# A change to a kernel

A Trainium2 kernel in raw Bass. Each change is traced through the code before it is run; then its result is given, and at the end why.

## The inputs

From the reference program:

~~~python
kernel_name = 'mk_seq_postln_d1_jaxref_r8_98d79b'
~~~

The reference program's inputs, by name, type and shape:

~~~text
L0_attn_x: float32 [1, 2048, 128]
L0_attn_Wq: float32 [128, 128]
L0_attn_Wk: float32 [128, 128]
L0_attn_Wv: float32 [128, 128]
L0_attn_u: float32 [16, 8]
L0_attn_v: float32 [16, 8]
L0_attn_Wo: float32 [128, 128]
L0_attn_bo: float32 [128]
L0_ffn_w_gate: float32 [352, 128]
L0_ffn_w_up: float32 [352, 128]
L0_ffn_w_down: float32 [128, 352]
~~~

## The kernel

This version passes the check below. Parts that the changes do not touch are left out, as marked.

~~~python
from contextlib import ExitStack
import numpy as np
import concourse.bass as bass
from concourse import mybir
ALU = mybir.AluOpType
ACT = mybir.ActivationFunctionType
AX = mybir.AxisListType
F32 = mybir.dt.float32
BF16 = mybir.dt.bfloat16
S, C, H = 2048, 128, 16
DK = C // H
T = S // 128
INNER = 352
SCALE = float(DK) ** -0.5
NEG = -1.0e30
LN_EPS = 1e-5
COMBOS = 6
TYPE_ROWS = COMBOS * DK
SCORE_ROWS = 2 * TYPE_ROWS
SHIFT_ROW = SCORE_ROWS
STACK_ROWS = SHIFT_ROW + 2
Q_RUNS = [(0, 0, 3), (3, 1, 2), (5, 2, 1)]
K_RUNS = [(0, 3), (3, 2), (5, 1)]
STACK_DMAS = 4 * len(Q_RUNS) + 2 * len(K_RUNS)
RING = 3
STEPS = T + 1
LEAD = STEPS + 2
ALL_STEPS = H * STEPS
BODY = RING * STEPS
TURNS = 4
SLOTS = 2
STRIP_DIAGONAL = 128
ECOLS = 512
def constants():
# ... lines 35 to 38 left out
    turn = np.stack([np.concatenate([sin, sin]), np.concatenate([cos, -cos])]).astype(np.float32)
    def key_rows(at):
        whole = np.concatenate([np.cos(at * w[:, None]), np.sin(at * w[:, None])]).astype(np.float32)
        parts, left = [], whole
        for _ in range(3):
            parts.append(left.astype(bf))
            left = left - parts[-1].astype(np.float32)
        return np.concatenate([parts[p] for _, n in K_RUNS for p in range(n)] + [np.ones((2, S), bf)])
# ... lines 47 to 56 left out
QU, RA, KK = range(3)
MIDS_C = 2.0 ** 22 + 1
HALF_GRID = 1.5 * 2.0 ** 22
TIE_DOWN = 1.0 - 2.0 ** -22
BLK = 16
CH = [(0, 128), (128, 128), (256, 96)]
W_COLS = 2 * 3 * 128 + INNER
def blocks(ap):
    return ap.rearrange("p (n b) -> p n b", b=BLK)
def wide(ap, n):
    shape = list(ap.shape)
    return ap.rearrange("p (n o) -> p n o", o=1).to_broadcast([shape[0], shape[1], n])
class Fp4:
    def __init__(self, sb, name, width):
        nb = width // BLK
        self.top = sb(name + "_top", [128, nb], F32)
        self.scl = sb(name + "_scl", [128, nb], F32)
        self.inv = sb(name + "_inv", [128, nb], F32)
        self.a = sb(name + "_a", [128, width], F32)
        self.low = sb(name + "_low", [128, width], F32)
        self.high = sb(name + "_high", [128, width], F32)
        self.ss = sb(name + "_ss", [128, width], F32)
    def dve(self, dve, link, dst, mag, scaled, signed, signed_count, ready):
        link(dve.tensor_reduce(self.top[:], blocks(mag), AX.X, ALU.max))
        dve.tensor_scalar(self.scl[:], self.top[:], 1.0 / 6.0, 1e-12, ALU.mult, ALU.max).then_inc(scaled[0], 1)
        dve.wait_ge(*scaled)
        link(dve.reciprocal(self.inv[:], self.scl[:]))
        link(dve.tensor_scalar(self.inv[:], self.inv[:], TIE_DOWN, None, ALU.mult))
        link(dve.tensor_tensor(blocks(self.a[:]), blocks(mag), wide(self.inv[:], BLK), ALU.mult))
        link(dve.tensor_scalar(self.low[:], self.a[:], 1.0, HALF_GRID, ALU.min, ALU.add))
        link(dve.tensor_scalar(self.a[:], self.a[:], 1.0, None, ALU.max))
        link(dve.scalar_tensor_tensor(self.high[:], self.a[:], MIDS_C, self.a[:], ALU.mult, ALU.subtract))
        link(dve.scalar_tensor_tensor(self.high[:], self.a[:], MIDS_C, self.high[:], ALU.mult, ALU.subtract))
        link(dve.scalar_tensor_tensor(self.a[:], self.low[:], HALF_GRID + 1, self.high[:], ALU.subtract, ALU.add))
        dve.wait_ge(signed, signed_count)
        dve.tensor_tensor(dst, self.a[:], self.ss[:], ALU.mult).then_inc(ready, 1)
    def pool(self, pool, sgn, scaled, scaled_count, signed):
        pool.wait_ge(scaled, scaled_count)
        pool.tensor_tensor(blocks(self.ss[:]), blocks(sgn), wide(self.scl[:], BLK), ALU.mult).then_inc(signed, 1)
def load_stack(sp, kind, part, rows, qst, kst, r, loaded):
    for v in range(2):
        if kind == KK:
            for first, n in K_RUNS:
                at = first * DK
                sp.dma_start(kst[at:at + n * DK, r, v, :], part[KK, 0:n, rows, 0:S]).then_inc(loaded, 16)
        else:
            ahead = v if kind == RA else 0
            for first, p, n in Q_RUNS:
                at = (TYPE_ROWS if kind == RA else 0) + first * DK
                src = part[kind, p, rows, ahead:ahead + S].rearrange("(o d) s -> o d s", o=1) \
                    .to_broadcast([n, DK, S])
                sp.dma_start(qst[at:at + n * DK, r, v, :], src).then_inc(loaded, 16)
def program(nc, a, out):
    part = nc.dram_tensor("parts", (3, 3, 128, S + 1), BF16, kind="Internal").ap()
    with ExitStack() as ctx:
        def sb(name, shape, dt, scope=ctx):
            return scope.enter_context(nc.sbuf_tensor(name, shape, dt))
        def sem(name):
            return ctx.enter_context(nc.semaphore(name))
        banks = ctx.enter_context(nc.psum_tensor("banks", [128, 8, 512], F32))
# ... lines 117 to 121 left out
        xb = sb("xb", [128, T, C], F32)
# ... lines 123 to 125 left out
        wdT = sb("wdT", [128, 3, 128], F32)
# ... lines 127 to 155 left out
        with ExitStack() as pre:
            def sbp(name, shape, dt):
                return sb(name, shape, dt, pre)
# ... lines 159 to 167 left out
            with nc.Block() as block:
                @block.sync
                def _(sp):
# ... lines 171 to 183 left out
                    for c in range(4):
                        for n in (KK, QU, RA):
                            at = slice(512 * c, 512 * c + 512 + (c == 3 and n == RA))
                            sp.wait_ge(lo_done[n], c + 1 + (n == RA))
                            sp.dma_start(part[n, :, :, at].rearrange("k p s -> p k s"),
                                         prt[:, n, :, at]).then_inc(parts_out[n], 16)
                    for n in (KK, QU, RA):
                        sp.wait_ge(parts_out[n], 64)
# ... lines 192 to 194 left out
                    def by_token(t):
                        if t >= 2:
                            pe.wait_ge(nat_taken, t - 1)
                        pe.matmul(banks[:, 6 + t % 2, 0:256], xT[:, 128 * t:128 * t + 128], w1[:],
                                  start=True, stop=True)
                        pe.matmul(banks[:, 6 + t % 2, 256:512], xT[:, 128 * t + 1:128 * t + 129], w2[:],
                                  start=True, stop=True).then_inc(nat_done, 1)
# ... lines 202 to 218 left out
                def _(act):
# ... lines 220 to 234 left out
                    def by_token(t):
                        act.wait_ge(nat_done, t + 1)
                        act.copy(nat[:, t, :], banks[:, 6 + t % 2, :]).then_inc(nat_taken, 1)
                    for c in range(4):
                        at = slice(512 * c, 512 * c + 512)
                        act.wait_ge(proj_done, 3 * c + 3)
                        if c >= 2:
                            act.wait_ge(res_done[KK], c - 1)
                        act.copy(val[:, KK, c % 2, :], banks[:, 3 * (c % 2) + 2, :]).then_inc(whole[KK], 1)
                        for n in (KK, QU, RA):
                            act.wait_ge(whole[n], c + 1)
                            act.copy(prt[:, n, 0, at], val[:, n, c % 2, :]).then_inc(hi_done[n], 1)
                        for n in (KK, QU, RA):
                            act.wait_ge(res_done[n], c + 1)
                            act.copy(prt[:, n, 1, at], res[:, n, :]).then_inc(mid_done[n], 1)
                        if c >= 1:
                            by_token(2 * c - 2)
# ... lines 252 to 296 left out
def attention(nc, ctx, a, out, banks, masks, eye32, nat, z, nshift, xb, part, xb_in, borow, wguT, wdT,
              o_raw, zprod, qst, kst, stack_in, urow, strip, no_next, in_rest, fixed_in, until_finish):
    eye, m_pb = masks[:, 0, :], masks[:, 1, :]
    def sb(name, shape, dt, scope=ctx):
        return scope.enter_context(nc.sbuf_tensor(name, shape, dt))
    def sem(name):
        return ctx.enter_context(nc.semaphore(name))
    def slot(n):
        return banks[:, 2 * (n % SLOTS):2 * (n % SLOTS) + 2, :].rearrange("p b c -> p (b c)")
    def piece(n):
        return banks[:, 4 + n % 3, :]
# ... lines 308 to 334 left out
    def max_event(P, half):
        return 2 * P + half + 2 * max(0, (P - 1 + half) // STEPS)
    def shift_event(h):
        return 2 * STEPS * (h + 1) + 2 * h + (h < H - 1)
    EVENTS = 2 * STEPS + 2
    MASKS = 2 * T + 8
    def mask_event(G):
        return MASKS * (G // STEPS) + min(2 * (G % STEPS) + 2, 2 * T) + 8 * (G % STEPS == T)
    with ExitStack() as att:
# ... lines 344 to 355 left out
        def val(k, first, per_head):
            return first if k is None else first + k * (RING * per_head)
        def turn_val(k, first, per_turn):
            return first if k is None else first + k * per_turn
        def head(k, h):
            return h if k is None else h + k * RING
        with nc.Block() as block:
            @block.sync
            def _(sp):
                def load(k, h):
                    r = h % RING
                    hh = head(k, h)
                    rows = bass.ds(hh * DK, DK) if k is not None else slice(h * DK, h * DK + DK)
                    if h >= RING:
                        sp.wait_ge(score_ready, val(k, 4 * STEPS * (h - RING + 1), 4 * STEPS))
                    for kind in (KK, QU, RA):
                        load_stack(sp, kind, part, rows, qst, kst, r, stack_in[r])
                def shift(k, h):
                    r = h % RING
                    sp.wait_ge(max_taken, val(k, shift_event(h) + 1 + (h == H - 1), EVENTS))
                    for v in range(2):
                        sp.dma_start(qst[SHIFT_ROW:SHIFT_ROW + 2, r, v, :], shT[:]).then_inc(shift_in[r], 16)
# ... lines 378 to 389 left out
            def _(pe):
                def max_shift(k, P):
                    h = P // STEPS
                    e = shift_event(h - 1)
                    pe.wait_ge(max_parts, val(k, 4 * h, 4))
                    pe.wait_ge(max_taken, val(k, e - 1, EVENTS))
                    pe.transpose(slot(e)[0:32, 0:64].bitcast(BF16), nhl[:].rearrange("p k t -> p (k t)"), eye) \
                        .then_inc(max_ready, 2)
                def max_pass(k, P, half):
# ... lines 399 to 406 left out
                    for b in range(2):
# ... lines 408 to 419 left out
                        else:
                            todo = []
                            for x in range(4):
                                q = slice(j0 + 128 * x, j0 + 128 * x + 128)
                                todo.append((o[:, 128 * x:128 * x + 128], qst[0:SCORE_ROWS, r, 1, q],
                                             kst[0:SCORE_ROWS, r, 1, q]))
# ... lines 426 to 431 left out
                def scores(k, G, x):
                    h, jb = G // STEPS, G % STEPS
                    r = h % RING
                    if jb == 0 and x == 0:
                        pe.wait_ge(shift_in[r], turn_val(k, 32 * (h // RING + 1), 32))
                    n = 4 * G + x
# ... lines 438 to 441 left out
                    if jb < T:
                        cut = min(max(128 * jb - i0, 0), 512)
                        j = slice(128 * jb, 128 * jb + 128)
                        todo = []
                        if cut > 0:
                            todo.append((o[:, 0:cut], kst[0:STACK_ROWS, r, 1, j],
                                         qst[0:STACK_ROWS, r, 1, i0:i0 + cut]))
                        if cut < 512:
                            todo.append((o[:, cut:512], kst[0:STACK_ROWS, r, 0, j],
                                         qst[0:STACK_ROWS, r, 0, i0 + cut:i0 + 512]))
                    else:
                        todo = []
                        for y in range(4):
                            q = slice(i0 + 128 * y, i0 + 128 * y + 128)
                            todo.append((o[:, 128 * y:128 * y + 128], kst[0:STACK_ROWS, r, 1, q],
                                         qst[0:STACK_ROWS, r, 1, q]))
# ... lines 458 to 461 left out
                def values(k, G):
# ... lines 463 to 470 left out
                    if jb < T:
                        for x in range(4):
                            ins = pe.matmul(pv_bank[32 * x:32 * x + 32, :], vst[:, r, jb, :], et[:, g, x, :],
                                            start=(jb == 0), stop=False, skip_group_check=True)
                    else:
                        for y in range(4):
                            for x in range(4):
                                c = slice(128 * y, 128 * y + 128)
                                ins = pe.matmul(pv_bank[32 * x:32 * x + 32, c], vst[:, r, 4 * x + y, :],
                                                et[:, g, x, c], start=False, stop=(y == 3),
                                                skip_group_check=True)
                    ins.then_inc(pv_done, 1)
                def step(k, G):
                    P = G + LEAD
                    going = P < ALL_STEPS or k is not None
                    scores(k, G, 0)
                    if going:
                        max_pass(k, P, 0)
                    scores(k, G, 1)
                    scores(k, G, 2)
                    shifting = P % STEPS == 0 and P <= ALL_STEPS
                    if going and not shifting:
                        max_pass(k, P, 1)
                    scores(k, G, 3)
                    if shifting:
                        max_shift(k, P)
                    if G >= 1:
                        values(k, G - 1)
                    if going and shifting:
                        max_pass(k, P, 1)
                pe.wait_ge(fixed_in, 16 * RING)
# ... lines 502 to 513 left out
                for m in range(2):
                    for c in range(3):
                        at = (3 * m + c) * 128
                        pe.transpose(banks[:, m, 128 * c:128 * c + 128], w_mag[:, at:at + 128], eye32[:])
                for c, (r0, n) in enumerate(CH):
                    ins = pe.transpose(banks[0:n, 2, 128 * c:128 * c + 128],
# ... lines 520 to 523 left out
            def _(act):
                def step(k, G):
                    g = G % RING
                    if G >= RING or k is not None:
                        act.wait_ge(pv_done, val(k, G - RING + 1, STEPS))
                    for x in range(4):
                        n = 4 * G + x
                        act.wait_ge(score_ready, val(k, n + 1, 4 * STEPS))
                        act.activation(et[:, g, x, :], piece(n), ACT.Exp, scale=SCALE).then_inc(exp_done, 1)
                act.wait_ge(w_pad, 1)
                for m, w in enumerate(("L0_ffn_w_gate", "L0_ffn_w_up")):
                    for c, (r0, n) in enumerate(CH):
                        at = (3 * m + c) * 128
                        act.dma_start(w_sgn[0:n, at:at + 128], a[w][r0:r0 + n, :]).then_inc(w_in, 16)
                act.dma_start(w_sgn[:, 768:W_COLS], a["L0_ffn_w_down"]).then_inc(w_in, 16)
                act.wait_ge(w_in, 112)
# ... lines 540 to 549 left out
                act.wait_ge(w_T, 1)
                act.copy(wguT[:, 0, :], banks[:, 0, 0:384])
                act.copy(wguT[:, 1, :], banks[:, 1, 0:384])
                act.copy(wdT[:, 0:2, :], banks[:, 2, 0:256].rearrange("p (c n) -> p c n", c=2))
                act.copy(wdT[0:96, 2, :], banks[0:96, 2, 256:384])
            @block.vector
            def _(dve):
                def shift_parts(k, h):
                    hh = slice(h, h + 1) if k is None else bass.ds(head(k, h), 1)
                    zh = z[:, hh, :].rearrange("p o t -> p (o t)")
                    dve.wait_ge(max_taken, val(k, max_event(STEPS * h + STEPS - 1, 1) + 1, EVENTS))
                    dve.wait_ge(max_plain, val(k, (T + 1) * (h + 1) + 1, T + 1))
                    dve.tensor_reduce(m1[:, 0, :], mx[:].rearrange("p k t -> p t k"), AX.X, ALU.max) \
                        .then_inc(max_parts, 1)
                    dve.wait_ge(max_parts, val(k, 4 * h + 1, 4))
                    dve.tensor_tensor(m1[:, 1, :], m1[:, 0, :], zh, ALU.max).then_inc(max_parts, 1)
                    dve.wait_ge(max_parts, val(k, 4 * h + 2, 4))
                    if h >= 1:
# ... lines 568 to 572 left out
                def max_step(k, P):
                    h, t = P // STEPS, P % STEPS
                    if t == 0 and h >= 1:
                        e = shift_event(h - 1)
                        dve.wait_ge(max_ready, val(k, e + 2, EVENTS))
                        if h >= 2:
                            dve.wait_ge(shift_in[(h - 2) % RING], turn_val(k, 32 * ((h - 2) // RING + 1), 32))
                        dve.tensor_copy(shT[:], slot(e)[0:32, 0:64].bitcast(BF16)).then_inc(max_taken, 2)
                        hh = slice(h - 1, h) if k is None else bass.ds(head(k, h - 1), 1)
                        dve.wait_ge(max_parts, val(k, 4 * h, 4))
                        dve.tensor_tensor(nshift[:, hh, :].rearrange("p o t -> p (o t)"), nhl[:, 0, :], nhl[:, 1, :],
                                          ALU.add).then_inc(shift_kept, 1)
                    if P >= ALL_STEPS and k is None:
                        return
                    for half in range(2):
                        e = max_event(P, half)
                        dve.wait_ge(max_ready, val(k, e + 1, EVENTS))
                        if t < T and half in (t // 8, (t + 1) // 8):
                            d = 128 * t - 1024 * half
                            plain, rest = (slice(0, d), slice(d, 1024)) if d > 0 else (slice(512, 1024), slice(0, 512))
                            dve.tensor_reduce(mx[:, 3 + half, t:t + 1], slot(e)[:, plain], AX.X, ALU.max) \
                                .then_inc(max_plain, 1)
                            at = STRIP_DIAGONAL - d
                            dve.tensor_tensor_reduce(out=masked_scores[:, half, rest], in0=slot(e)[:, rest],
                                                     in1=strip[:, at + rest.start:at + rest.stop], scale=1.0,
                                                     scalar=-3.0e38, op0=ALU.add, op1=ALU.max,
                                                     accum_out=mx[:, half, t:t + 1]).then_inc(max_taken, 1)
                        elif t < T:
                            dve.tensor_reduce(mx[:, half, t:t + 1], slot(e), AX.X, ALU.max).then_inc(max_taken, 1)
                        else:
                            dve.tensor_reduce(mx[:, 2, 8 * half:8 * half + 8],
                                              slot(e).rearrange("p (n c) -> p n c", c=128),
                                              AX.X, ALU.max).then_inc(max_taken, 1)
                    if t == T:
                        shift_parts(k, h)
                def step(k, G):
                    if G % STEPS == 1 and G > STEPS:
                        h = G // STEPS - 1
                        hh = slice(h, h + 1) if k is None else bass.ds(head(k, h), 1)
                        dve.wait_ge(pv_done, val(k, STEPS * (h + 1), STEPS))
                        dve.tensor_copy(o_raw[:, hh, :].rearrange("p o c -> p (o c)"), pv_bank) \
                            .then_inc(pv_free, 1)
                    if G + LEAD <= ALL_STEPS or k is not None:
                        max_step(k, G + LEAD)
                dve.memset(mx[:], -3.0e38).then_inc(max_plain, 1)
# ... lines 618 to 639 left out
                def link(ins):
                    done[0] += 1
                    ins.then_inc(w_chain, 1)
                    dve.wait_ge(w_chain, done[0])
# ... lines 644 to 648 left out
            def _(pool):
# ... lines 650 to 655 left out
                def stage(k, h):
                    at = slice(C + h * DK, C + h * DK + DK) if k is None else \
                        bass.ds(head(k, h) * DK + C, DK)
                    pool.tensor_copy(vst[:, h % RING, :, 0:DK], nat[:, :, at]).then_inc(v_staged, 1)
                def step(k, G):
                    h, jb = G // STEPS, G % STEPS
                    e = et[:, G % RING, :, :].rearrange("p x c -> p (x c)")
                    if jb < T:
                        pool.wait_ge(exp_done, val(k, 4 * G + jb // 4 + 1, 4 * STEPS))
                        cell = e[0:1, 128 * jb - 1:128 * jb] if jb > 0 else spare[:]
                        pool.tensor_tensor(cell, zeros[0:1, 0:1], zeros[0:1, 0:1], ALU.add).then_inc(masked, 1)
                        tile = e[:, 128 * jb:128 * jb + 128]
                        pool.affine_select(tile, tile, [[1, 128]], ALU.is_ge, 0.0, base=0, channel_multiplier=-1) \
                            .then_inc(masked, 1)
                    else:
                        for x in range(4):
                            four = et[:, G % RING, x, :].rearrange("p (n c) -> p n c", n=4)
# ... lines 673 to 675 left out
                            pool.affine_select(four[:, :, 0:127], four[:, :, 0:127], [[0, 4], [-1, 127]],
                                               ALU.is_ge, 0.0, base=-2, channel_multiplier=1).then_inc(masked, 1)
                    if jb == 5 and (h + 2 < H or k is not None):
                        pool.wait_ge(pv_done, val(k, STEPS * h + 1, STEPS))
                        stage(k, h + 2)
# ... lines 681 to 687 left out
                pool.wait_ge(xb_in, 32)
                pool.tensor_tensor(xb[:], xb[:], borow[:].rearrange("p (o c) -> p o c", o=1)
                                   .to_broadcast([128, T, C]), ALU.add)
                step(None, 0)
# ... lines 692 to 698 left out
    until_finish.close()
    finish(nc, ctx, a, out, banks, eye32, nat, z, nshift, xb, o_raw, wguT, wdT)
BT = 4
NB = T // BT
def finish(nc, ctx, a, out, banks, eye32, nat, z, nshift, xb, o_raw, wguT, wdT):
    def sb(name, shape, dt):
        return ctx.enter_context(nc.sbuf_tensor(name, shape, dt))
    def sem(name):
        return ctx.enter_context(nc.semaphore(name))
    BC = BT * C
    HI = 2 * INNER
    wo = sb("wo", [128, C], F32)
    half = sb("half", [128, BT], F32)
    o_nat = sb("o_nat", [128, T, H, DK + 1], F32)
    ez = sb("ez", [128, H, T], F32)
    zs = sb("zs", [128, H, T], F32)
    rden = sb("rden", [128, T, H], F32)
    zv = sb("zv", [128, 2, BT, H, DK], F32)
    att = sb("att", [128, 2, BC], F32)
    attT = sb("attT", [128, 2, BC], F32)
    x1 = sb("x1", [128, 4, BC], F32)
    x_mag = sb("x_mag", [128, BC], F32)
    x_sgn = sb("x_sgn", [128, BC], F32)
    xq = sb("xq", [128, 2, BC], F32)
    xqT = sb("xqT", [128, 2, BC], F32)
    gate = sb("gate", [128, 2, INNER], F32)
    hid = sb("hid", [128, 2, HI], F32)
    h_mag = sb("h_mag", [128, 2, HI], F32)
    h_sgn = sb("h_sgn", [128, 2, HI], F32)
    hq = sb("hq", [128, 2, HI], F32)
    hqT = sb("hqT", [128, 2, BT, 3, 128], F32)
    yo = sb("yo", [128, 2, BC], F32)
    x_fp4 = Fp4(sb, "x_fp4", BC)
    h_fp4 = Fp4(sb, "h_fp4", HI)
    y = [sb(f"y{n}", [128, BC], F32) for n in range(2)]
    square = sb("square", [128, 2, BC], F32)
    total = [sb(f"total{n}", [128, BT], F32) for n in range(2)]
    nmean = [sb(f"nmean{n}", [128, BT], F32) for n in range(2)]
    var = [sb(f"var{n}", [128, BT], F32) for n in range(2)]
    rstd = [sb(f"rstd{n}", [128, BT], F32) for n in range(2)]
    wo_in = sem("wo_in")
    half_set = sem("half_set")
    o_T = sem("o_T")
    o_even = sem("o_even")
    o_odd = sem("o_odd")
    zs_done = sem("zs_done")
    ez_done = sem("ez_done")
    zv_done = sem("zv_done")
    att_done = sem("att_done")
    att_T = sem("att_T")
    att_copied = sem("att_copied")
    wo_done = sem("wo_done")
    summed = [sem(f"summed{n}") for n in range(2)]
    squared = [sem(f"squared{n}") for n in range(2)]
    veps_done = [sem(f"veps_done{n}") for n in range(2)]
    rstd_done = [sem(f"rstd_done{n}") for n in range(2)]
    bank5_read = sem("bank5_read")
    x1_done = sem("x1_done")
    x_parts = sem("x_parts")
    x_scaled = sem("x_scaled")
    x_signed = sem("x_signed")
    xq_done = sem("xq_done")
    xq_T = sem("xq_T")
    xq_copied = sem("xq_copied")
    gu_done = sem("gu_done")
    gate_done = sem("gate_done")
    hid_done = sem("hid_done")
    h_parts = sem("h_parts")
    h_scaled = sem("h_scaled")
    h_signed = sem("h_signed")
    hq_done = sem("hq_done")
    hq_T = sem("hq_T")
    hq_copied = sem("hq_copied")
    down_done = sem("down_done")
    yo_done = sem("yo_done")
    stored = [sem("stored_0"), sem("stored_1")]
    chain = sem("dve_chain")
    x_out = out.rearrange("b (n t p) c -> (b n) p t c", p=128, t=BT)
    def tiles(ap):
        return ap.rearrange("p (t c) -> p t c", t=BT)
    def o_view(h):
        return banks[:, h % 4, :].rearrange("p (c q d) -> p q c d", c=4, q=4)[:, :, :, 0:DK + 1]
    def o_dst(h):
        return o_nat[:, :, h, :].rearrange("p (q c) d -> p q c d", q=4)
    ORDER = ((1, "hidden0"), (2, "down_b"), (1, "silu1"), (1, "quant_h0"), (2, "down"), (0, "wo"), (1, "hidden1"), (0, "norm1"), (2, "norm2_out"), (-1, "attend"), (0, "norm1_out"), (0, "quant_x"), (0, "silu0"), (1, "down_a"), (1, "quant_h1"))
    def run(stages):
        for s in range(-1, NB + 2):
            for lag, name in ORDER:
                b = s - lag
                if 0 <= b < NB and name in stages:
                    stages[name](b)
    with nc.Block() as block:
        @block.sync
        def _(sp):
            sp.dma_start(wo[:], a["L0_attn_Wo"]).then_inc(wo_in, 16)
            def store(b):
                sp.wait_ge(yo_done, b + 1)
                sp.dma_start(x_out[b], tiles(yo[:, b % 2, :])).then_inc(stored[b % 2], 16)
            run({"norm2_out": store})
            for n in range(2):
                sp.wait_ge(stored[n], 16 * (NB // 2))
        @block.tensor
        def _(pe):
            for h in range(H):
                if h >= 4:
                    pe.wait_ge(o_even if h % 2 == 0 else o_odd, h // 2 - 1)
                for c in range(4):
                    ins = pe.transpose(banks[:, h % 4, 128 * c:128 * c + 128],
                                       o_raw[:, h, 128 * c:128 * c + 128], eye32[:])
                ins.then_inc(o_T, 1)
            pe.wait_ge(o_even, H // 2)
            pe.wait_ge(o_odd, H // 2)
            pe.wait_ge(wo_in, 16)
            def attend(b):
                p = b % 2
                pe.wait_ge(att_done, b + 1)
                if b == 1:
                    pe.wait_ge(att_copied, 1)
                elif b >= 2:
                    pe.wait_ge(xq_copied, b - 1)
                for i in range(BT):
                    c = slice(C * i, C * i + C)
                    ins = pe.transpose(banks[:, 4, c], att[:, p, c], eye32[:])
                ins.then_inc(att_T, 1)
            def out_product(b):
                p = b % 2
                pe.wait_ge(att_copied, b + 1)
                if b >= 1:
                    pe.wait_ge(bank5_read, max(b, 2 * b - 1))
                for i in range(BT):
                    c = slice(C * i, C * i + C)
                    ins = pe.matmul(banks[:, 5, c], attT[:, p, c], wo[:], start=True, stop=True)
                ins.then_inc(wo_done, 1)
            def quant_x(b):
                p = b % 2
                pe.wait_ge(xq_done, b + 1)
                pe.wait_ge(att_copied, min(b + 2, NB))
                for i in range(BT):
                    c = slice(C * i, C * i + C)
                    ins = pe.transpose(banks[:, 4, c], xq[:, p, c], eye32[:])
                ins.then_inc(xq_T, 1)
            def gate_up(b, hf):
                pe.wait_ge(xq_copied, b + 1)
                for i in (2 * hf, 2 * hf + 1):
                    t = BT * b + i
                    if t >= 2:
                        pe.wait_ge(hid_done, t - 1)
                    for m in range(2):
                        ins = pe.matmul(banks[:, 2 * (t % 2) + m, 0:INNER], xqT[:, b % 2, C * i:C * i + C],
                                        wguT[:, m, 0:INNER], start=True, stop=True)
                    ins.then_inc(gu_done, 1)
            def quant_h(b, hf):
                n = 2 * b + hf
                pe.wait_ge(hq_done, n + 1)
                if n >= 1:
                    pe.wait_ge(hq_copied, n)
                for i in range(2):
                    for c, (r0, w) in enumerate(CH):
                        bank, at = (6, 256 * i + 128 * c) if c < 2 else (7, 128 * i)
                        ins = pe.transpose(banks[0:w, bank, at:at + 128],
                                           hq[:, n % 2, INNER * i + r0:INNER * i + r0 + w], eye32[:])
                ins.then_inc(hq_T, 1)
            def down(b, hf):
                pe.wait_ge(hq_copied, 2 * b + hf + 1)
                if hf == 0:
                    pe.wait_ge(bank5_read, min(2 * b + 2, NB + b))
                for i in (2 * hf, 2 * hf + 1):
                    for c, (r0, w) in enumerate(CH):
                        ins = pe.matmul(banks[:, 5, C * i:C * i + C], hqT[0:w, b % 2, i, c, :], wdT[0:w, c, :],
                                        start=(c == 0), stop=(c == 2))
                if hf == 1:
                    ins.then_inc(down_done, 1)
            run({"attend": attend, "wo": out_product, "quant_x": quant_x,
                 "down_a": lambda b: down(b, 0), "down_b": lambda b: down(b, 1),
                 "silu0": lambda b: gate_up(b, 0), "silu1": lambda b: gate_up(b, 1),
                 "quant_h0": lambda b: quant_h(b, 0), "quant_h1": lambda b: quant_h(b, 1)})
        @block.scalar
        def _(act):
            act.wait_ge(zs_done, 1)
            act.activation(ez[:], zs[:], ACT.Exp, scale=SCALE).then_inc(ez_done, 1)
            for h in range(0, H, 2):
                act.wait_ge(o_T, h + 1)
                act.copy(o_dst(h), o_view(h)).then_inc(o_even, 1)
            def attend(b):
                act.wait_ge(att_T, b + 1)
                act.copy(attT[:, b % 2, :], banks[:, 4, :]).then_inc(att_copied, 1)
            def silu(b, hf):
                for t in (BT * b + 2 * hf, BT * b + 2 * hf + 1):
                    act.wait_ge(gu_done, t + 1)
                    if t >= 2:
                        act.wait_ge(hid_done, t - 1)
                    act.activation(gate[:, t % 2, :], banks[:, 2 * (t % 2), 0:INNER], ACT.Silu) \
                        .then_inc(gate_done, 1)
            def parts(b, hf):
                n = 2 * b + hf
                act.wait_ge(hid_done, 2 * n + 2)
                if n >= 2:
                    act.wait_ge(h_signed, n - 1)
                    act.wait_ge(hq_done, n - 1)
                act.activation(h_mag[:, n % 2, :], hid[:, n % 2, :], ACT.Abs).then_inc(h_parts, 1)
                act.activation(h_sgn[:, n % 2, :], hid[:, n % 2, :], ACT.Sign).then_inc(h_parts, 1)
            def squares(n, b):
                act.wait_ge(summed[n], b + 1)
                if b >= 1:
                    act.wait_ge(rstd_done[n], b)
                for i in range(BT):
                    ins = act.activation(square[:, n, C * i:C * i + C], y[n][:, C * i:C * i + C], ACT.Square,
                                         bias=nmean[n][:, i:i + 1], accum_out=var[n][:, i:i + 1])
                ins.then_inc(squared[n], 1)
            def norm1_out(b):
                act.wait_ge(x1_done, b + 1)
                if b >= 1:
                    act.wait_ge(x_signed, b)
                    act.wait_ge(xq_done, b)
                act.activation(x_mag[:], x1[:, b, :], ACT.Abs).then_inc(x_parts, 1)
                act.activation(x_sgn[:], x1[:, b, :], ACT.Sign).then_inc(x_parts, 1)
            def quant_x(b):
                act.wait_ge(xq_T, b + 1)
                if b >= 2:
                    act.wait_ge(gu_done, BT * (b - 1))
                act.copy(xqT[:, b % 2, :], banks[:, 4, :]).then_inc(xq_copied, 1)
            def quant_h(b, hf):
                act.wait_ge(hq_T, 2 * b + hf + 1)
                if b >= 2:
                    act.wait_ge(down_done, b - 1)
                i = slice(2 * hf, 2 * hf + 2)
                act.copy(hqT[:, b % 2, i, 0:2, :], banks[:, 6, :].rearrange("p (i c n) -> p i c n", i=2, c=2))
                act.copy(hqT[0:96, b % 2, i, 2, :], banks[0:96, 7, 0:256].rearrange("p (i n) -> p i n", i=2)) \
                    .then_inc(hq_copied, 1)
            run({"attend": attend, "silu0": lambda b: silu(b, 0), "silu1": lambda b: silu(b, 1), "hidden0": lambda b: parts(b, 0),
                 "hidden1": lambda b: parts(b, 1), "norm1": lambda b: squares(0, b), "norm1_out": norm1_out,
                 "down": lambda b: squares(1, b), "quant_x": quant_x,
                 "quant_h0": lambda b: quant_h(b, 0), "quant_h1": lambda b: quant_h(b, 1)})
        @block.gpsimd
        def _(pool):
            pool.memset(half[:], -0.5).then_inc(half_set, 1)
            pool.wait_ge(half_set, 1)
            pool.wait_ge(ez_done, 1)
            def weigh_next(b):
                if b >= 2:
                    pool.wait_ge(att_done, b - 1)
                t = slice(BT * b, BT * b + BT)
                pool.tensor_tensor(zv[:, b % 2, :, :, :],
                                   nat[:, t, 3 * C:4 * C].rearrange("p t (h d) -> p t h d", h=H),
                                   ez[:, :, t].rearrange("p h (t o) -> p t h o", o=1)
                                   .to_broadcast([128, BT, H, DK]), ALU.mult).then_inc(zv_done, 1)
            weigh_next(0)
            weigh_next(1)
            def norm(n, b):
                pool.wait_ge(squared[n], b + 1)
                pool.tensor_scalar(var[n][:], var[n][:], 1.0 / C, LN_EPS, ALU.mult, ALU.add).then_inc(veps_done[n], 1)
                pool.wait_ge(veps_done[n], b + 1)
                if b >= 1:
                    pool.wait_ge(x1_done if n == 0 else yo_done, b)
                pool.tensor_tensor(rstd[n][:], var[n][:], half[:], ALU.pow).then_inc(rstd_done[n], 1)
            def norm1(b):
                norm(0, b)
                if b + 2 < NB:
                    weigh_next(b + 2)
            def quant_x(b):
                pool.wait_ge(x_parts, 2 * b + 2)
                if b >= 1:
                    pool.wait_ge(xq_done, b)
                x_fp4.pool(pool, x_sgn[:], x_scaled, b + 1, x_signed)
            def quant_h(b, hf):
                n = 2 * b + hf
                pool.wait_ge(h_parts, 2 * n + 2)
                if n >= 1:
                    pool.wait_ge(hq_done, n)
                h_fp4.pool(pool, h_sgn[:, n % 2, :], h_scaled, n + 1, h_signed)
            run({"norm1": norm1, "down": lambda b: norm(1, b), "quant_x": quant_x,
                 "quant_h0": lambda b: quant_h(b, 0), "quant_h1": lambda b: quant_h(b, 1)})
        @block.vector
        def _(dve):
            done = [0]
            def link(ins):
                done[0] += 1
                ins.then_inc(chain, 1)
                dve.wait_ge(chain, done[0])
            dve.tensor_tensor(zs[:], z[:], nshift[:], ALU.add).then_inc(zs_done, 1)
            for h in range(1, H, 2):
                dve.wait_ge(o_T, h + 1)
                dve.tensor_copy(o_dst(h), o_view(h)).then_inc(o_odd, 1)
            dve.wait_ge(ez_done, 1)
            dve.wait_ge(o_odd, H // 2)
            dve.wait_ge(o_even, H // 2)
            link(dve.tensor_tensor(rden[:], o_nat[:, :, :, DK:DK + 1].rearrange("p t h o -> p t (h o)"),
                                   ez[:].rearrange("p h t -> p t h"), ALU.add))
            link(dve.reciprocal(rden[:], rden[:]))
            def attend(b):
                p, t = b % 2, slice(BT * b, BT * b + BT)
                dve.wait_ge(zv_done, b + 1)
                link(dve.tensor_tensor(zv[:, p, :, :, :], zv[:, p, :, :, :], o_nat[:, t, :, 0:DK], ALU.add))
                if b >= 2:
                    dve.wait_ge(att_T, b - 1)
                dve.tensor_tensor(att[:, p, :].rearrange("p (t h d) -> p t h d", t=BT, h=H), zv[:, p, :, :, :],
                                  rden[:, t, :].rearrange("p t (h e) -> p t h e", e=1)
                                  .to_broadcast([128, BT, H, DK]), ALU.mult).then_inc(att_done, 1)
            def center(n, product, residual):
                for i in range(BT):
                    c = slice(C * i, C * i + C)
                    ins = dve.tensor_tensor_reduce(out=y[n][:, c], in0=product[:, c], in1=residual[:, i, :], scale=1.0,
                                                   scalar=0.0, op0=ALU.add, op1=ALU.add, accum_out=total[n][:, i:i + 1])
                ins.then_inc(bank5_read, 1)
                uses[0] += 1
                dve.wait_ge(bank5_read, uses[0])
                dve.tensor_scalar(nmean[n][:], total[n][:], -1.0 / C, None, ALU.mult).then_inc(summed[n], 1)
            def scaled(dst, n, ready):
                for i in range(BT):
                    c = slice(C * i, C * i + C)
                    ins = dve.tensor_scalar(dst[:, c], y[n][:, c], nmean[n][:, i:i + 1], rstd[n][:, i:i + 1],
                                            ALU.add, ALU.mult)
                ins.then_inc(ready, 1)
            uses = [0]
            def norm1(b):
                dve.wait_ge(wo_done, b + 1)
                if b >= 1:
                    dve.wait_ge(x1_done, b)
                center(0, banks[:, 5, :], xb[:, BT * b:BT * b + BT, :])
            def norm1_out(b):
                dve.wait_ge(rstd_done[0], b + 1)
                scaled(x1[:, b, :], 0, x1_done)
            def down(b):
                dve.wait_ge(down_done, b + 1)
                if b >= 1:
                    dve.wait_ge(yo_done, b)
                center(1, banks[:, 5, :], tiles(x1[:, b, :]))
            def norm2_out(b):
                dve.wait_ge(rstd_done[1], b + 1)
                if b >= 2:
                    dve.wait_ge(stored[b % 2], 16 * (b // 2))
                scaled(yo[:, b % 2, :], 1, yo_done)
            def quant_x(b):
                dve.wait_ge(x_parts, 2 * b + 2)
                if b >= 2:
                    dve.wait_ge(xq_T, b - 1)
                x_fp4.dve(dve, link, xq[:, b % 2, :], x_mag[:], (x_scaled, b + 1), x_signed, b + 1, xq_done)
            def hidden(b, hf):
                for t in (BT * b + 2 * hf, BT * b + 2 * hf + 1):
                    dve.wait_ge(gate_done, t + 1)
                    if t % 2 == 0 and t >= 4:
                        dve.wait_ge(h_parts, t - 2)
                    dve.tensor_tensor(hid[:, (t // 2) % 2, INNER * (t % 2):INNER * (t % 2) + INNER],
                                      gate[:, t % 2, :], banks[:, 2 * (t % 2) + 1, 0:INNER], ALU.mult) \
                        .then_inc(hid_done, 1)
            def quant_h(b, hf):
                n = 2 * b + hf
                dve.wait_ge(h_parts, 2 * n + 2)
                if n >= 2:
                    dve.wait_ge(hq_T, n - 1)
                h_fp4.dve(dve, link, hq[:, n % 2, :], h_mag[:, n % 2, :], (h_scaled, n + 1), h_signed, n + 1,
                          hq_done)
            run({"attend": attend, "hidden0": lambda b: hidden(b, 0), "hidden1": lambda b: hidden(b, 1),
                 "norm1": norm1, "norm1_out": norm1_out, "down": down,
                 "quant_x": quant_x, "norm2_out": norm2_out,
                 "quant_h0": lambda b: quant_h(b, 0), "quant_h1": lambda b: quant_h(b, 1)})
_INS = ["L0_attn_x", "L0_attn_Wq", "L0_attn_Wk", "L0_attn_Wv", "L0_attn_u", "L0_attn_v", "L0_attn_Wo",
        "L0_attn_bo", "L0_ffn_w_gate", "L0_ffn_w_up", "L0_ffn_w_down"]
def kernel(**inputs):
    import concourse.bacc as bacc
    from concourse.bass_utils import run_bass_kernel_spmd
    arrays = {n: np.ascontiguousarray(inputs[n]) for n in _INS}
    xt = np.zeros((C, S + 1), arrays["L0_attn_x"].dtype)
    xt[:, :S] = arrays["L0_attn_x"][0].T
    swap = np.arange(C).reshape(H, 2, DK // 2)[:, ::-1].reshape(C)
    v = arrays["L0_attn_v"].reshape(C)
    arrays["xT"] = xt
    arrays["wq_swapped"] = np.ascontiguousarray(arrays["L0_attn_Wq"][:, swap])
    arrays["head_bias"] = np.ascontiguousarray(np.stack([arrays["L0_attn_u"].reshape(C), v, v[swap]], 1))
    arrays.update(constants())
    nc = bacc.Bacc("TRN2", target_bir_lowering=False, num_devices=1)
    aps = {n: nc.dram_tensor(n, x.shape, mybir.dt.from_np(x.dtype), kind="ExternalInput").ap()
           for n, x in arrays.items()}
    out = nc.dram_tensor("out", (1, S, C), F32, kind="ExternalOutput").ap()
# ... lines 1073 to 1076 left out
~~~

## The check

Each version is built for the chip and then run in the instruction-level simulator with its race detector on. The run must end, and the outputs must be finite and agree with the reference within bounds. A version can fail by a data race, a semaphore race, a deadlock, NaN or inf, wrong values, a read of memory that it has not written, or a refusal by the build. The simulator fills memory that was never written with NaN and refuses most reads of bytes that still belong to an earlier tile.

## Change 1, to the kernel above

~~~diff
--- before.py
+++ after.py
@@ -752,7 +752,7 @@
     squared = [sem(f"squared{n}") for n in range(2)]
     veps_done = [sem(f"veps_done{n}") for n in range(2)]
     rstd_done = [sem(f"rstd_done{n}") for n in range(2)]
-    bank5_read = sem("bank5_read")
+    product_read = [sem(f"product_read{n}") for n in range(2)]
     x1_done = sem("x1_done")
     x_parts = sem("x_parts")
     x_scaled = sem("x_scaled")
@@ -780,7 +780,7 @@
         return banks[:, h % 4, :].rearrange("p (c q d) -> p q c d", c=4, q=4)[:, :, :, 0:DK + 1]
     def o_dst(h):
         return o_nat[:, :, h, :].rearrange("p (q c) d -> p q c d", q=4)
-    ORDER = ((1, "hidden0"), (2, "down_b"), (1, "silu1"), (1, "quant_h0"), (2, "down"), (0, "wo"), (1, "hidden1"), (0, "norm1"), (2, "norm2_out"), (-1, "attend"), (0, "norm1_out"), (0, "quant_x"), (0, "silu0"), (1, "down_a"), (1, "quant_h1"))
+    ORDER = ((1, "hidden0"), (2, "down_b"), (1, "silu1"), (2, "down"), (0, "wo"), (1, "quant_h0"), (0, "norm1"), (1, "hidden1"), (2, "norm2_out"), (0, "norm1_out"), (-1, "attend"), (0, "quant_x"), (0, "silu0"), (1, "down_a"), (1, "quant_h1"))
     def run(stages):
         for s in range(-1, NB + 2):
             for lag, name in ORDER:
@@ -824,7 +824,7 @@
                 p = b % 2
                 pe.wait_ge(att_copied, b + 1)
                 if b >= 1:
-                    pe.wait_ge(bank5_read, max(b, 2 * b - 1))
+                    pe.wait_ge(product_read[0], b)
                 for i in range(BT):
                     c = slice(C * i, C * i + C)
                     ins = pe.matmul(banks[:, 5, c], attT[:, p, c], wo[:], start=True, stop=True)
@@ -854,17 +854,17 @@
                     pe.wait_ge(hq_copied, n)
                 for i in range(2):
                     for c, (r0, w) in enumerate(CH):
-                        bank, at = (6, 256 * i + 128 * c) if c < 2 else (7, 128 * i)
+                        bank, at = (6, 256 * i + 128 * c) if c < 2 else (2 * i + 1, INNER)
                         ins = pe.transpose(banks[0:w, bank, at:at + 128],
                                            hq[:, n % 2, INNER * i + r0:INNER * i + r0 + w], eye32[:])
                 ins.then_inc(hq_T, 1)
             def down(b, hf):
                 pe.wait_ge(hq_copied, 2 * b + hf + 1)
-                if hf == 0:
-                    pe.wait_ge(bank5_read, min(2 * b + 2, NB + b))
+                if hf == 0 and b >= 1:
+                    pe.wait_ge(product_read[1], b)
                 for i in (2 * hf, 2 * hf + 1):
                     for c, (r0, w) in enumerate(CH):
-                        ins = pe.matmul(banks[:, 5, C * i:C * i + C], hqT[0:w, b % 2, i, c, :], wdT[0:w, c, :],
+                        ins = pe.matmul(banks[:, 7, C * i:C * i + C], hqT[0:w, b % 2, i, c, :], wdT[0:w, c, :],
                                         start=(c == 0), stop=(c == 2))
                 if hf == 1:
                     ins.then_inc(down_done, 1)
@@ -923,7 +923,7 @@
                     act.wait_ge(down_done, b - 1)
                 i = slice(2 * hf, 2 * hf + 2)
                 act.copy(hqT[:, b % 2, i, 0:2, :], banks[:, 6, :].rearrange("p (i c n) -> p i c n", i=2, c=2))
-                act.copy(hqT[0:96, b % 2, i, 2, :], banks[0:96, 7, 0:256].rearrange("p (i n) -> p i n", i=2)) \
+                act.copy(hqT[0:96, b % 2, i, 2, :], banks[0:96, 1:4:2, INNER:INNER + 128]) \
                     .then_inc(hq_copied, 1)
             run({"attend": attend, "silu0": lambda b: silu(b, 0), "silu1": lambda b: silu(b, 1), "hidden0": lambda b: parts(b, 0),
                  "hidden1": lambda b: parts(b, 1), "norm1": lambda b: squares(0, b), "norm1_out": norm1_out,
@@ -994,14 +994,13 @@
                 dve.tensor_tensor(att[:, p, :].rearrange("p (t h d) -> p t h d", t=BT, h=H), zv[:, p, :, :, :],
                                   rden[:, t, :].rearrange("p t (h e) -> p t h e", e=1)
                                   .to_broadcast([128, BT, H, DK]), ALU.mult).then_inc(att_done, 1)
-            def center(n, product, residual):
+            def center(n, b, product, residual):
                 for i in range(BT):
                     c = slice(C * i, C * i + C)
                     ins = dve.tensor_tensor_reduce(out=y[n][:, c], in0=product[:, c], in1=residual[:, i, :], scale=1.0,
                                                    scalar=0.0, op0=ALU.add, op1=ALU.add, accum_out=total[n][:, i:i + 1])
-                ins.then_inc(bank5_read, 1)
-                uses[0] += 1
-                dve.wait_ge(bank5_read, uses[0])
+                ins.then_inc(product_read[n], 1)
+                dve.wait_ge(product_read[n], b + 1)
                 dve.tensor_scalar(nmean[n][:], total[n][:], -1.0 / C, None, ALU.mult).then_inc(summed[n], 1)
             def scaled(dst, n, ready):
                 for i in range(BT):
@@ -1009,12 +1008,11 @@
                     ins = dve.tensor_scalar(dst[:, c], y[n][:, c], nmean[n][:, i:i + 1], rstd[n][:, i:i + 1],
                                             ALU.add, ALU.mult)
                 ins.then_inc(ready, 1)
-            uses = [0]
             def norm1(b):
                 dve.wait_ge(wo_done, b + 1)
                 if b >= 1:
                     dve.wait_ge(x1_done, b)
-                center(0, banks[:, 5, :], xb[:, BT * b:BT * b + BT, :])
+                center(0, b, banks[:, 5, :], xb[:, BT * b:BT * b + BT, :])
             def norm1_out(b):
                 dve.wait_ge(rstd_done[0], b + 1)
                 scaled(x1[:, b, :], 0, x1_done)
@@ -1022,7 +1020,7 @@
                 dve.wait_ge(down_done, b + 1)
                 if b >= 1:
                     dve.wait_ge(yo_done, b)
-                center(1, banks[:, 5, :], tiles(x1[:, b, :]))
+                center(1, b, banks[:, 7, :], tiles(x1[:, b, :]))
             def norm2_out(b):
                 dve.wait_ge(rstd_done[1], b + 1)
                 if b >= 2:
~~~

### Trace

1. Hunks in order.
- `bank5_read` becomes two semaphores, `product_read[0]` and `product_read[1]`.
- `ORDER`: `down`, `wo` move ahead of `quant_h0`; `norm1` ahead of `hidden1`; `norm1_out` ahead of `attend`.
- PE `out_product` waits `product_read[0] >= b`; bank 5.
- PE `quant_h`: chunk c=2 goes to bank `2*i+1` (1 or 3), columns 352:480, partitions 0:96, instead of bank 7.
- PE `down`: waits `product_read[1] >= b` for hf=0, b>=1; writes bank 7.
- ACT `quant_h`: the second copy reads `banks[0:96, 1:4:2, 352:480]`.
- DVE `center` takes b, increments and waits `product_read[n]`; `uses` is removed.
- DVE `norm1` and `down` pass b; `down` reads bank 7.

2. Queues in step s under the new `ORDER` (argument is b).
- PE: down_b(s-2), gate_up(s-1,1), wo(s), quant_h(s-1,0), attend(s+1), quant_x(s), gate_up(s,0), down_a(s-1), quant_h(s-1,1).
- ACT: parts(s-1,0), silu(s-1,1), squares(1,s-2), quant_h(s-1,0), squares(0,s), parts(s-1,1), norm1_out(s), attend(s+1), quant_x(s), silu(s,0), quant_h(s-1,1).
- DVE: hidden(s-1,0), down(s-2), quant_h(s-1,0), norm1(s), hidden(s-1,1), norm2_out(s-2), norm1_out(s), attend(s+1), quant_x(s), quant_h(s-1,1).
- POOL: norm(1,s-2), quant_h(s-1,0), norm1(s), quant_x(s), quant_h(s-1,1).

3. Bank 5 is now written by `out_product` alone. For b=1, 2, 3 it waits `product_read[0] >= 1, 2, 3`, raised by the last reduce of `center(0, b-1)`, the only reader. DVE's own wait `b + 1` matches one increment per call. Closed by `pe.wait_ge(product_read[0], b)`.

4. Bank 7 is written by `down` alone in the stage loop. b=0 has no wait on `product_read[1]`; no earlier instruction of `finish` touches bank 7. b=3, hf=0 waits for 3, the read of `center(1, 2)`, issued early in step 4 on DVE, before PE reaches down_a(3) late in step 4. hf=1 writes columns 256:512 in the next step, before `down_done` releases DVE. Each `start=True` clears only written-bits, and the groups i run one after another, so finished columns keep their data.

5. Legality of the new operands. 352+128 = 480 fits in 512 columns; byte offset 1408 is a multiple of 4; the transpose is fp32. ACT may read PSUM, and the view [96, 2, 128] matches `hqT[0:96, b % 2, i, 2, :]`. The bytes are written by PE `quant_h(n)` and read after `act.wait_ge(hq_T, 2 * b + hf + 1)`; the next write waits `hq_copied >= n + 1`. At byte level the region is ordered and written before it is read.

6. Does the new order deadlock? Step 1: DVE hidden(0,0) gives `hid_done` 2; ACT parts(0,0); PE gate_up(0,1) needs `hid_done` 1, 2; wo(1) needs `att_copied` 2 and `product_read[0]` 1, both from step 0. DVE quant_h(0,0) needs `h_parts` 2 and POOL's `h_signed` 1; PE then ACT quant_h(0,0) follow. DVE norm1(1), ACT squares(0,1), POOL norm1(1), which needs `x1_done` 1 and, for weigh_next(3), `att_done` 2 from step 0. DVE hidden(0,1) needs `gate_done` 4. attend(2) on PE needs `xq_copied` 1; quant_x(1) needs `att_copied` 3 from ACT attend(2). In step 3, down(1) needs `yo_done` 1 from step 2, and ACT quant_h(2,0) needs `down_done` 1. In step 5 only the lag-2 stages remain, each fed by step 4 or by an earlier stage. Every wait points to an earlier position, so no cycle forms.

7. Banks 1 and 3 already hold the up product: `gate_up` writes `banks[:, 2 * (t % 2) + m, 0:INNER]` with m=1, and DVE `hidden` reads `banks[:, 2 * (t % 2) + 1, 0:INNER]` on all 128 partitions. The Trainium skill, page "PSUM — Partial Sum Buffer", states that two engines touching one bank and quadrant at once collide even at disjoint columns, reads against reads included, and that guarding must go by bank. Partitions 0:96 share quadrants 0 to 2. So each new access to banks 1 and 3 needs an order against the old ones.

8. PE quant_h(0,0) in step 1 (n=0). It waits `hq_done >= 1`, raised by DVE quant_h(0,0), which lies after hidden(0,0), so the reads for t=0, 1 precede it. The reads for t=2, 3 in hidden(0,1) come later on DVE. Does anything hold them behind the transposes? `hidden` waits `gate_done >= 3, 4`, from ACT silu(0,1), which precedes ACT quant_h(0,0) and waits only `gu_done` and `hid_done`. The `h_parts` wait needs t>=4. Between them DVE runs norm1(1), waiting `wo_done >= 2` and `x1_done >= 1`. In the new order wo(1) precedes quant_h(0,0) on PE, so `wo_done` says nothing of the transposes. DVE waits `hq_T` only in `quant_h` for n>=2. The PE writes to banks 1 and 3 and DVE's reads of the same banks are unordered.

9. The timing makes the overlap plausible: DVE's increment of `hq_done` releases six PE transposes, while DVE goes through the five instructions of `center(0, 1, ...)` and then reads bank 1 for t=2 and bank 3 for t=3.

10. ACT quant_h(0,0) reads banks 1 and 3 after `hq_T >= 1`. DVE never waits on `hq_copied`, and ACT waits `hid_done >= 4` only later, in parts(0,1). ACT's read and DVE's hidden(0,1) reads are a second unordered pair, timed right after step 9's transposes. The pattern repeats in steps 2, 3, 4 for n=2, 4, 6: for n=2, hidden(1,1) at t=6 waits `h_parts >= 4`, raised in step 1, which orders nothing here.

11. hf=1, step 1 (n=1). PE quant_h(0,1) follows gate_up(1,0) on PE and waits `hq_done >= 2`. DVE goes on to hidden(1,0) of step 2, waiting `gate_done` 5, 6 from silu(1,0), which precedes ACT quant_h(0,1), and `h_parts >= 2`. Again DVE reads banks 1 and 3 with no order against the transposes or ACT's copy, here with no DVE instruction in between. PE gate_up(1,1) then writes banks 1 and 3 after `xq_copied` and `hid_done` waits; down_b(0) ahead of it waits `hq_copied >= 2`, which closes that one pair.

12. Values. The transposes with their bit clearing leave columns 0:352 untouched, and the gate/up matmuls are single groups with `start=True, stop=True`, so without a collision the numbers would hold. Buffer reuse of `y`, `var`, `x_mag` and `att` rests on explicit waits that the diff leaves alone. The attention lines left out are not reached by the diff.

13. Weighing. The split semaphores close banks 5 and 7, the queues do not deadlock, and the new operands are legal. The lack of order between PE's writes and ACT's reads at columns 352:480 and DVE's reads at columns 0:352 of banks 1 and 3 holds on every schedule, first at n=0 in step 1 and more tightly at n=1. The bytes are disjoint, so the only doubt is whether the check judges by bank; it counts a PSUM bank conflict as a data race. The forecast is a failure by bank conflict on bank 1 or 3 during `quant_h` of block 0.

Verdict before the run: it fails with a data race (chance of passing: 20 in 100).

### Result

The version failed with a data race.

~~~text
PsumBankConflict: PSUM bank conflict (core 0): DVE READ(banks) and the earlier PE WRITE(banks) both use PSUM bank 1, partitions 0-31, and nothing orders them: the earlier instruction is PE instruction #4452 and engine DVE is only synchronized with PE instructions through #4449.
Prior Instruction I-7772 :  PE Matmult out=[dt.float32@banks_set+864:[[4096, 96], [1, 128]]] in=[dt.float32@eye32_set:[[128, 128], [1, 128]], dt.float32@hq_set+256:[[1408, 128], [1, 96]]] start_tensor_calc=True stop_tensor_calc=True is_transpose=True tile_size=(128, 128) tile_position=(0, 0) 
Current Instruction I-8387 : DVE TensorTensor wait:S[gate_done]>=3 out=[dt.float32@hid_set+704:[[1408, 128], [1, 352]]] in=[dt.float32@gate_set:[[704, 128], [1, 352]], dt.float32@banks_set+512:[[4096, 128], [1, 352]]] op=AluOpType.mult  update:S[hid_done]++1
~~~

## Trying a fix

Step 8 found it. `PE Matmult` I-7772 writes float offset 864, which is bank 1, column 352; `DVE TensorTensor` I-8387 reads bank 1 from offset 512 after `gate_done` 3. Step 10's ACT read shares the fault. The third chunk needs a bank whose readers are already ordered.

~~~diff
--- before.py
+++ after.py
@@ -855,5 +855,5 @@
                 for i in range(2):
                     for c, (r0, w) in enumerate(CH):
-                        bank, at = (6, 256 * i + 128 * c) if c < 2 else (2 * i + 1, INNER)
+                        bank, at = (6, 256 * i + 128 * c) if c < 2 else (7, 256 + 128 * i)
                         ins = pe.transpose(banks[0:w, bank, at:at + 128],
                                            hq[:, n % 2, INNER * i + r0:INNER * i + r0 + w], eye32[:])
@@ -924,5 +924,5 @@
                 i = slice(2 * hf, 2 * hf + 2)
                 act.copy(hqT[:, b % 2, i, 0:2, :], banks[:, 6, :].rearrange("p (i c n) -> p i c n", i=2, c=2))
-                act.copy(hqT[0:96, b % 2, i, 2, :], banks[0:96, 1:4:2, INNER:INNER + 128]) \
+                act.copy(hqT[0:96, b % 2, i, 2, :], banks[0:96, 7, 256:512].rearrange("p (i n) -> p i n", i=2)) \
                     .then_inc(hq_copied, 1)
             run({"attend": attend, "silu0": lambda b: silu(b, 0), "silu1": lambda b: silu(b, 1), "hidden0": lambda b: parts(b, 0),
~~~

In bank 7, `hq_done` puts `quant_h(b, 0)` after DVE's `center(1, b - 1, ...)`, and `hq_copied` puts ACT's reads before each `down`. Columns 256:512 are free until `down(b, 1)`, so `down(b, 0)` keeps its sums in 0:256. The split semaphores, the new `ORDER` and the separate banks 5 and 7 for the two products stay. No wait is added, so no new cycle arises; a fault in the reordered later steps is the remaining risk. Chance of passing: 90 in 100.

The patched version passed the check.

The pass confirms that bank 7 carries the third chunk without a race and with right values; the patched version was not run on a chip. It cures the fault through waits already present, adding none. It gives up bank 7 as the down product's alone. "ACT's reads before each `down`" fits only the matching half: the copy in `quant_h(b, 1)` follows `down(b, 0)`, through PE's queue and `hq_T`. No other printed place needs mending.

## Why change 1 failed

The Trainium skill, page "PSUM — Partial Sum Buffer", gives the rule: two engines on one bank and quadrant need an order, even at disjoint columns. Before the change the third chunk lay in bank 7, and the stage loop's writer of banks 1 and 3, `gate_up`, was ordered through `gu_done`, `gate_done` and `hid_done`. Change 1 put the chunk in banks 1 and 3, where `wo_done` orders DVE after `out_product(1)` only, and nothing orders the transposes that follow it against the reads of `hidden(0, 1)`. On a chip an overlap would raise `PSUM_COLLISION` and could give DVE wrong read data; change 1 was not run on a chip.

The trace in hindsight. Step 8 decided it, resting on the bank rule of step 7. The result settles the doubt of step 13: the check judges two engines' accesses to PSUM by bank and quadrant, not by bytes. The further pairs of steps 10 and 11 follow from the code but were not reported; the patched version has neither, because its `quant_h` no longer touches banks 1 and 3. The timing remarks of steps 9 to 11 are estimates, and no run tested them. The pass also bears out that the new `ORDER` and the split semaphores work with the third chunk in bank 7.

To carry over. When a change moves a write or a read into a PSUM bank that is already in use, list the accesses to that bank and quadrant, and for each new access find what orders it against every access by a different engine; disjoint columns give no protection.
